# A change to a kernel

A Trainium2 kernel in raw Bass. Each change is traced through the code before it is run; then its result is given, and at the end why.

## The inputs

The reference program's inputs, by name, type and shape:

~~~text
x: float32 [2048, 128]
adj: int32 [2048, 2048]
L0_gnn_W: float32 [128, 128]
L0_gnn_b_W: float32 [128]
L0_gnn_a_vec: float32 [256]
L0_gnn_b_a: float32 [1]
L0_ffn_Wr: float32 [128, 64]
L0_ffn_br: float32 [64]
L0_ffn_W1: float32 [64, 128, 256]
L0_ffn_b1: float32 [64, 256]
L0_ffn_W2: float32 [64, 256, 128]
L0_ffn_b2: float32 [64, 128]
~~~

## The kernel

This version passes the check below. Parts that the changes do not touch are left out, as marked.

~~~python
from contextlib import ExitStack
import concourse.bass as bass
from concourse import mybir
def build(nc, x, adj, weights, biases, w1, b1, w2, b2, out):
    F32, BF16, I32, U32 = mybir.dt.float32, mybir.dt.bfloat16, mybir.dt.int32, mybir.dt.uint32
    ALU, ACT = mybir.AluOpType, mybir.ActivationFunctionType
    AX = mybir.AxisListType
    P = 128
    N, D = x.shape
    T = N // P
    E = b2.shape[0]
    HID = w2.shape[2] * P
    HB = HID // P
    TOPK = 2
    GRP = 4
    START = [0, 4, 8, 11, 14, T]
    NG = len(START) - 1
    SIZE = [START[q + 1] - START[q] for q in range(NG)]
    SLOT = [0, GRP, 0, 3, 6]
    COUNTED = 3
    TURNED = [7, 11, 14, T, T + 2]
    CHOSEN = [9, 13, 15, T + 1, T + 3]
# ... lines 23 to 50 stand in the diff
            def carve(width, *dims):
                view = arena[:, at[0]:at[0] + width]
                at[0] += width
                return view
            return carve
        carve = carver([HEAD * HID])
        trow = carve(N)
        pen = carve(N).bitcast(BF16).rearrange("p (s n) -> p s n", s=2)
        adj_r = carve(2 * N).bitcast(BF16).rearrange("p (s n) -> p s n", s=4)
        low_r = carve(2 * N).rearrange("p (s n) -> p s n", s=2)
        z_r = carve(3 * N).rearrange("p (s n) -> p s n", s=3)
        pt_r = carve(2 * T * P).rearrange("p (s t i) -> p s t i", s=2, t=T)
        h = carve(T * (D + 2)).rearrange("p (t d) -> p t d", t=T)
        carve = carver([0])
        w1_all = carve(RING * HID)
        w1s = w1_all.rearrange("p (e h) -> p e h", e=RING)
# ... lines 67 to 89 stand in the diff
        before = sb("before", [P, P], BF16)
        upto = sb("upto", [P, P], BF16)
        ones = sb("ones", [P, P], BF16)
        iota_p = sb("iota_p", [P, P])
# ... lines 94 to 111 stand in the diff
        r_slot, r_hot = (sb(f"r_{k}", [E, TAB]) for k in ("slot", "hot"))
        b1_s = sb("b1_s", [E, HID])
        pidx_i = sb("pidx_i", [P, 1], I32)
        pidx = sb("pidx", [P, 1])
        ids = sb("ids", [P, T, TOPK], I32)
        expo = sb("expo", [P, T])
        wts = sb("wts", [P, 2 * D + E + 4])
        w_s, wt_s, wr_s = wts[:, 0:D], wts[:, D:2 * D + 1], wts[:, 2 * D + 1:2 * D + 1 + E]
        a_s, bw_c = wts[:, 2 * D + 1 + E:2 * D + 3 + E], wts[:, 2 * D + 3 + E:2 * D + 4 + E]
        a_sum = sb("a_sum", [P, 1])
        bss = sb("bss", [P, D + 1 + E])
        hbias, br_s = bss[:, 0:D + 1], bss[:, D + 1:D + 1 + E]
        b2_s = sb("b2_s", [TOPK * E, D])
# ... lines 125 to 136 left out
        idxf = sb("idxf", [P, T, TOPK])
        hot = sb("hot", [P, TOPK, 2 * GRP, E])
# ... lines 139 to 141 left out
        rk = sb("rk", [P, TOPK, GRP, E])
        rank = sb("rank", [P, TOPK, GRP])
        posf = sb("posf", [P, TOPK, GRP])
        pos = sb("pos", [P, T, TOPK], I32)
        gd = sb("gd", [P, GRP])
        ge = sb("ge", [P, GRP])
        gs = sb("gs", [P, GRP])
        gate = sb("gate", [P, TOPK, T])
# ... lines 150 to 156 stand in the diff
        d_w2 = sem("d_w2")
        d_late1 = [sem(f"d_late1_{i}") for i in range((E - RING) // LATE)]
# ... lines 159 to 164 stand in the diff
        s_stat = sem("s_stat")
        s_rstd = sem("s_rstd")
# ... lines 167 to 210 left out
        s_tp = sem("s_tp")
        s_tab = sem("s_tab")
        s_edge = sem("s_edge")
        s_num = sem("s_num")
        s_mark = sem("s_mark")
        s_frac = sem("s_frac")
# ... lines 217 to 219 left out
        s_above = sem("s_above")
        s_gidx = sem("s_gidx")
        s_mask = sem("s_mask")
        s_zero = sem("s_zero")
        s_tri = sem("s_tri")
        e_g = [sem(f"e_g{i}") for i in range(UG)]
        e_w = sem("e_w")
        e_xt = sem("e_xt")
        e_xts = sem("e_xts")
# ... lines 229 to 233 left out
        e_gated = sem("e_gated")
        e_put = sem("e_put")
# ... lines 236 to 241 left out
        def hp(p, b):
            return bank[2 * (p % 2) + b][:, 0:P]
# ... lines 244 to 250 stand in the diff
            return low_r[:, t % 2, :]
# ... lines 252 to 263 stand in the diff
            for c in range(4):
                sp.dma_start(xs[:, 4 * c:4 * c + 4, :], xt[:, 4 * c:4 * c + 4, :]).then_inc(d_x[c], 16)
            for t in range(8, T):
                sp.wait_ge(s_lk, t - 3)
                e0, ne = (t - 8) * (RING // 8), RING // 8
                sp.dma_start(w2s[:, e0:e0 + ne, :, :], w2[:, e0:e0 + ne, :, :]).then_inc(d_w2, 16)
            for c in range(RING // HEAD):
                if c == 1:
                    sp.wait_ge(s_z, T)
                if c == RING // HEAD - 1:
# ... lines 274 to 276 left out
            for c in range((E - RING) // LATE):
                e0, u0 = RING + c * LATE, c * LATE
                done = NB + u0 + LATE - 1
                sp.wait_ge(e_w, done)
                sp.dma_start(w1s[:, u0:u0 + LATE, :], w1[:, e0:e0 + LATE, :]).then_inc(d_late1[c], 16)
# ... lines 282 to 288 stand in the diff
            for c in range(4):
                sp.wait_ge(s_f2, c + 1)
# ... lines 291 to 293 left out
        def _(pool):
            def link(ins, n=[0]):
                n[0] += 1
                ins.then_inc(s_pl, 1)
                pool.wait_ge(s_pl, n[0])
# ... lines 299 to 303 left out
            link(pool.memset(ident[:, :], 0.0))
            pool.affine_select(out=ident[:, :], in_=ident[:, :], compare_op=ALU.not_equal, fill=1.0,
                               base=0, pattern=[[-1, P]], channel_multiplier=1).then_inc(s_const, 1)
            pool.memset(h[:, :, D + 1:D + 2], 1.0).then_inc(s_pool, 1)
            link(pool.memset(ones[:, :], 1.0))
            pool.affine_select(out=before[:, :], in_=ones[:, :], compare_op=ALU.is_gt, fill=0.0,
                               base=0, pattern=[[1, P]], channel_multiplier=-1).then_inc(s_pool, 1)
            pool.affine_select(out=upto[:, :], in_=ones[:, :], compare_op=ALU.is_ge, fill=0.0,
                               base=0, pattern=[[1, P]], channel_multiplier=-1).then_inc(s_pool, 1)
            pool.iota(iota_i[:, :], pattern=[[1, P]], base=0, channel_multiplier=0)
            pool.iota(ids[:, :, :], pattern=[[1, T], [N, TOPK]], base=0, channel_multiplier=T)
            link(pool.iota(pidx_i[:, :], pattern=[[1, 1]], base=0, channel_multiplier=1))
            pool.tensor_copy(iota_p[:, :], iota_i[:, :])
            pool.tensor_copy(pidx[:, :], pidx_i[:, :])
            pool.memset(cnt[:, 0, :], 0.0).then_inc(s_pool, 1)
            for c in range(4):
                pool.wait_ge(s_stat, c + 1)
                ct = slice(4 * c, 4 * c + 4)
                pool.tensor_tensor(rstd[:, ct], ve[:, ct], expo[:, ct], ALU.pow).then_inc(s_rstd, 1)
                load(c)
            def rstd_of(t):
                pool.wait_ge(s_mv2, t + 1)
                pool.tensor_scalar(ve2[:, t:t + 1], mv2[:, t, 1:2], EPS, None, ALU.add).then_inc(s_ve2, 1)
# ... lines 327 to 329 left out
                pool.tensor_scalar(nm2[:, t:t + 1], mv2[:, t, 0:1], rstd2[:, t:t + 1], -1.0, ALU.mult, ALU.mult).then_inc(s_nm2, 1)
            def counts(q):
# ... lines 332 to 334 left out
                for g in range(SIZE[q] - 1):
                    link(pool.tensor_tensor(cnt_t[:, g % 2, :], acc, b[:, g, :], ALU.add))
                    acc = cnt_t[:, g % 2, :]
                pool.tensor_tensor(cnt[:, q + 1, :], acc, b[:, SIZE[q] - 1, :], ALU.add).then_inc(s_cnt, 1)
            def place(q, t):
                pool.wait_ge(s_pos, q + 1)
                for k in range(TOPK):
# ... lines 342 to 372 stand in the diff
                    rstd_of(s - 3)
                if s + 5 < T:
                    load(s + 5)
                for q in range(NG):
                    if s == CHOSEN[q] and q < COUNTED:
                        counts(q)
# ... lines 379 to 399 stand in the diff
            act.dma_start(wts[:, :], weights).then_inc(d_small, 16)
            act.dma_start(bss[:, :], biases.to_broadcast([P, D + 1 + E])).then_inc(d_small, 16)
# ... lines 402 to 407 stand in the diff
            for b in range(4):
                act.wait_ge(s_tr, b + 1)
                act.activation(trow[:, 512 * b:512 * b + 512], bank[b][:, :], ACT.Copy, scale=-1.0).then_inc(s_trs, 1)
            def scores(t):
# ... lines 412 to 414 left out
                act.activation(r8[:, t:t + 1], tneg[:, t:t + 1], ACT.Relu, bias=s8[:, t:t + 1], scale=SLOPE - 1.0).then_inc(s_rv, 1)
                act.wait_ge(s_rv, t + 1)
                act.activation(c_lo[:, t:t + 1], tneg[:, t:t + 1], ACT.Identity, bias=r8[:, t:t + 1], scale=-SLOPE).then_inc(s_lo, 1)
                act.wait_ge(s_lo, t + 1)
                act.activation(low(t), z_r[:, t % 3, :], ACT.Identity, bias=c_lo[:, t:t + 1], scale=SLOPE).then_inc(s_low, 1)
            def evac(t):
                for b in range(4):
# ... lines 422 to 424 left out
                    act.activation(pt_r[:, t % 2, CB * b:CB * b + CB, :].rearrange("p c i -> p (c i)"),
                                   bank[b][:, :], ACT.Exp, scale=-1.0).then_inc(s_ea, 1)
            def norm(t):
                act.wait_ge(s_nm2, t + 1)
                act.activation(rows_out[:, t, :, 0:D],
                               xs[:, t, :].rearrange("p (k d) -> p k d", k=1).to_broadcast([P, TOPK, D]),
                               ACT.Identity, bias=nm2[:, t:t + 1], scale=rstd2[:, t:t + 1]).then_inc(s_row, 1)
            def route_a(q):
                act.wait_ge(s_x2t, q + 1)
                n = SIZE[q] * P
                act.activation(x2T[:, 0:n], M0[:, 0:n], ACT.Copy).then_inc(s_x2s, 1)
            def route_b(q):
                n = SIZE[q]
                act.wait_ge(s_gd, q + 1)
                act.activation(ge[:, 0:n], gd[:, 0:n], ACT.Exp).then_inc(s_ge, 1)
            for s in range(T + 4):
                if s < T:
                    scores(s)
                if 4 <= s <= T:
                    norm(s - 4)
                if 1 <= s <= T:
                    evac(s - 1)
                if T <= s < T + 3:
                    norm(s - 3)
                for q in range(NG):
                    if s == TURNED[q]:
# ... lines 451 to 464 stand in the diff
            def fetch(p):
                if RING <= p < E and (p - RING) % LATE == 0:
# ... lines 467 to 473 stand in the diff
            slots = load_words(act, "act_u", 1, 0, WORDS)
            for p in range(UW - 1):
                fetch(p)
            act.wait_ge(s_b1, 1)
            x_evac(0)
# ... lines 479 to 486 stand in the diff
                act.wait_ge(s_ct, q + 1)
                act.activation(combT[:, START[q] * P:START[q + 1] * P], bank[q][:, 0:SIZE[q] * P], ACT.Copy).then_inc(s_cts, 1)
        @block.vector
        def _(dve):
            chain = [0]
            def link(ins):
                chain[0] += 1
                ins.then_inc(s_dve, 1)
                dve.wait_ge(s_dve, chain[0])
            def stats(c):
# ... lines 497 to 499 left out
                link(ins)
                for t in range(4 * c, 4 * c + 4):
                    ins = dve.bn_aggr(mv[:, t, :], st[:, t, :])
                link(ins)
                dve.tensor_scalar(ve[:, 4 * c:4 * c + 4], mv[:, 4 * c:4 * c + 4, 1], EPS, None, ALU.add).then_inc(s_stat, 1)
            def scale(c):
                dve.wait_ge(s_rstd, c + 1)
                for t in range(4 * c, 4 * c + 4):
                    ins = dve.tensor_scalar(xh[:, t, :], xs[:, t, :], mv[:, t, 0:1], rstd[:, t:t + 1], ALU.subtract, ALU.mult)
                ins.then_inc(s_norm, 1)
            def h_evac(c):
                dve.wait_ge(s_h, c + 1)
                dve.tensor_tensor(h[:, 2 * c:2 * c + 2, 0:D + 1],
# ... lines 513 to 518 stand in the diff
            dve.tensor_copy(a2rep[:, :], a_s[:, 1:2].to_broadcast([P, P]))
            dve.tensor_copy(bwrep[:, :], bw_c[:, 0:1].to_broadcast([P, P]))
            dve.tensor_tensor(a_sum[:, :], a_s[:, 0:1], a_s[:, 1:2], ALU.add).then_inc(s_prep, 1)
            scale(0)
            stats(2)
            scale(1)
            stats(3)
            dve.wait_ge(s_wa, 1)
            dve.tensor_copy(a2w[:, :], bank[4][:, 0:P])
            dve.tensor_copy(wt_s[:, D:D + 1], bank[5][:, 0:1])
            dve.tensor_tensor(hbias[:, D:D + 1], bank[6][:, 0:1], hbias[:, D:D + 1], ALU.add).then_inc(s_was, 1)
            def penalty(t):
# ... lines 531 to 533 left out
                dve.tensor_scalar(pen[:, t % 2, :], adj_r[:, t % 4, :], 0, PENALTY, ALU.is_le, ALU.mult).then_inc(s_pen, 1)
            def scores(t):
# ... lines 536 to 540 left out
                dve.tensor_tensor_reduce(out=z_r[:, t % 3, :], in0=pen[:, t % 2, :], in1=trow[:, :], scale=1.0,
                                         scalar=HIGHEST, op0=ALU.add, op1=ALU.min, accum_out=tneg[:, t:t + 1]).then_inc(s_z, 1)
            def leaky(t):
                dve.wait_ge(s_low, t + 1)
                z = z_r[:, t % 3, :]
                dve.scalar_tensor_tensor(z, z, tneg[:, t:t + 1], low(t), ALU.subtract, ALU.min).then_inc(s_lk, 1)
            def residual(t):
                dve.wait_ge(s_o, t + 1)
                dve.reciprocal(rinv[:, t:t + 1], OB[t % 2][:, D + 1:D + 2]).then_inc(s_ri, 1)
                dve.wait_ge(s_ri, t + 1)
                dve.scalar_tensor_tensor(xs[:, t, :], OB[t % 2][:, 0:D], rinv[:, t:t + 1], xs[:, t, :],
                                         ALU.mult, ALU.add).then_inc(s_x1, 1)
# ... lines 553 to 556 left out
            def top2(q):
                n = SIZE[q]
                dve.wait_ge(s_lgp, q + 1)
                dve.tensor_tensor(lg[:, 0:n, :], M0[:, 0:n * E].rearrange("p (g e) -> p g e", g=n),
                                  br_s[:, :].rearrange("p (g e) -> p g e", g=1).to_broadcast([P, n, E]), ALU.add).then_inc(s_lg, 1)
# ... lines 562 to 564 left out
                link(ins)
                dve.tensor_tensor(gd[:, 0:n], top8[:, 0:n, 1], top8[:, 0:n, 0], ALU.subtract).then_inc(s_gd, 1)
                for g in range(n):
                    ins = dve.max_index(idx8[:, g, :], top8[:, g, :], lg[:, g, :])
                link(ins)
                rows = slice(START[q], START[q + 1])
                link(dve.tensor_copy(idxf[:, rows, :], idx8[:, 0:n, 0:TOPK]))
                if q >= 2:
                    dve.wait_ge(s_cnt, min(q - 1, 2))
                for k in range(TOPK):
                    ins = dve.tensor_tensor(hot[:, k, kept(q), :],
                                            iota_e[:, :].rearrange("p (g e) -> p g e", g=1).to_broadcast([P, n, E]),
                                            idxf[:, rows, k:k + 1].to_broadcast([P, n, E]), ALU.is_equal)
                link(ins)
                dve.tensor_tensor(both[:, kept(q), :], hot[:, 0, kept(q), :], hot[:, 1, kept(q), :], ALU.add).then_inc(s_both, 1)
            def place(q):
                n = SIZE[q]
                rows = slice(START[q], START[q + 1])
                dve.wait_ge(s_ge, q + 1)
                link(dve.tensor_scalar(gs[:, 0:n], ge[:, 0:n], 1.0, None, ALU.add))
                link(dve.reciprocal(gate[:, 0, rows], gs[:, 0:n]))
                dve.tensor_tensor(gate[:, 1, rows], ge[:, 0:n], gate[:, 0, rows], ALU.mult).then_inc(s_gate, 1)
                dve.wait_ge(s_rk, q + 1)
                for k in range(TOPK):
                    ins = dve.tensor_tensor(rk[:, k, 0:n, :], M1[:, 0:n * E].rearrange("p (g e) -> p g e", g=n),
# ... lines 590 to 599 stand in the diff
                dve.wait_ge(s_b2, q + 1)
                xq = xs[:, START[q]:START[q + 1], :].rearrange("p g d -> p (g d)")
                dve.tensor_tensor(xq, xq, bank[q][:, 0:SIZE[q] * P], ALU.add).then_inc(s_base, 1)
            scale(2)
            h_evac(0)
            h_evac(1)
            scale(3)
# ... lines 607 to 611 left out
                h_evac(c)
            dve.wait_ge(s_hs, 8)
# ... lines 614 to 619 stand in the diff
                if s + 1 < T:
                    penalty(s + 1)
# ... lines 622 to 625 left out
                for q in range(NG):
                    if s == CHOSEN[q]:
                        top2(q)
# ... lines 629 to 648 stand in the diff
            dve.tensor_scalar(r_blk[0:E, :], pair_of, last_e, None, ALU.is_gt)
            dve.tensor_scalar(r_slot[:, :], pair_of, last_e, turn_e[:, :], ALU.is_gt, ALU.mult).then_inc(s_step, 1)
            dve.wait_ge(s_step, 1)
            dve.tensor_scalar(r_lo[0:E, :], pair_of, last_e, side_e, ALU.is_gt, ALU.mult)
# ... lines 653 to 667 stand in the diff
                dve.tensor_scalar(hT[:, p % UH, 1, :], hp(p, 1), b1p[:, 1, p:p + 1], 0.0, ALU.add, ALU.max).then_inc(e_hb, 1)
            def gather(p, b):
                dve.wait_ge(e_y, p + 1)
                if p:
                    dve.wait_ge(e_acc, p)
                y = y_all[:, bass.ds(b, 1), :].rearrange("p b d -> p (b d)")
                dve.scalar_tensor_tensor(y, yp(p), mask[:, p:p + 1], y, ALU.mult, ALU.add).then_inc(e_acc, 1)
            dve.wait_ge(s_zero, 2)
            dve.wait_ge(s_tab, 1)
            blocks = load_words(dve, "dve_b", 0, 0, WORDS)
            dve.wait_ge(s_b1, 1)
            relu(0)
            relu(1)
# ... lines 681 to 692 stand in the diff
                dve.wait_ge(d_z[c], 16)
                if c == 0:
                    dve.wait_ge(s_base, NG)
                for k, done in enumerate((s_f1, s_f2)):
                    ct = slice(4 * c, 4 * c + 4)
                    dve.tensor_tensor(xs[:, ct, :], zl[:, k, ct, :], xs[:, ct, :], ALU.add).then_inc(done, 1)
                    dve.wait_ge(done, c + 1)
        @block.tensor
        def _(pe):
            pe.wait_ge(s_prep, 1)
            pe.matmul(bank[4][:, 0:P], w_s[:, :], a2rep[:, :], start=True, stop=True)
            pe.matmul(bank[5][:, 0:1], w_s[:, :], a_s[:, 0:1], start=True, stop=True)
            pe.matmul(bank[6][:, 0:1], bwrep[:, :], a_sum[:, :], start=True, stop=True).then_inc(s_wa, 1)
            pe.wait_ge(s_const, 1)
            def turn_x(b):
                pe.wait_ge(s_norm, b + 1)
                for c in range(CB):
                    ins = pe.transpose(bank[b][:, P * c:P * c + P], xh[:, CB * b + c, :], ident[:, :])
                ins.then_inc(s_xT, 1)
            def scores_row(b):
                pe.wait_ge(s_xTs, b + 1)
                pe.matmul(bank[b][:, :], a2w[:, :], xhT[:, 512 * b:512 * b + 512], start=True, stop=True).then_inc(s_tr, 1)
            def project(b):
                pe.wait_ge(s_xTs, b + 1)
                for c in (2 * b, 2 * b + 1):
                    if c >= 4:
                        pe.wait_ge(s_hs, c - 3)
                    for j in range(2):
                        t = 2 * c + j
                        ins = pe.matmul(bank[4 + c % 4][:, j * (D + 1):(j + 1) * (D + 1)], xhT[:, P * t:P * t + P],
# ... lines 723 to 748 left out
            def attend(t):
                if t >= 2:
                    pe.wait_ge(s_x1, t - 1)
                for j in range(T):
# ... lines 753 to 757 left out
                    ins = pe.matmul(OB[t % 2][:, 0:D + 2], pt_r[:, t % 2, j, :], h[:, j, :], start=(j == 0), stop=(j == T - 1))
                ins.then_inc(s_o, 1)
            def route_a(q):
# ... lines 761 to 763 left out
                for g in range(SIZE[q]):
                    ins = pe.transpose(M0[:, P * g:P * g + P], rows_out[:, START[q] + g, 0, 0:D], ident[:, :])
                ins.then_inc(s_x2t, 1)
            def route_b(q):
                pe.wait_ge(s_x2s, q + 1)
                for g in range(SIZE[q]):
                    ins = pe.matmul(M0[:, E * g:E * g + E], x2T[:, P * g:P * g + P], wr_s[:, :], start=True, stop=True)
# ... lines 771 to 774 left out
            def route_c(q):
# ... lines 776 to 779 left out
                for g in range(SIZE[q]):
                    rows = [(before, both[:, SLOT[q] + g, :])]
                    rows += [(ones, c) for c in earlier(q)]
                    rows += [(ones, both[:, SLOT[q] + j, :]) for j in range(g)]
                    for n, (lt, r) in enumerate(rows):
                        ins = pe.matmul(M1[:, E * g:E * g + E], lt[:, :], r, start=(n == 0), stop=(n == len(rows) - 1))
                ins.then_inc(s_rk, 1)
            for s in range(T + 3):
# ... lines 788 to 794 left out
                for q in range(NG):
                    if q < 2 and s == TURNED[q] - 1:
                        route_a(q)
                    if q != NG - 2 and s == TURNED[q] - (0 if q < 2 else 1 if q == 2 else 0):
# ... lines 799 to 821 stand in the diff
            pe.matmul(sides[:, 0:TAB], side[:, :], r_lo[:, :], start=True, stop=True)
            pe.matmul(sides[:, P:P + TAB], side[:, :], r_hi[:, :], start=True, stop=False)
            pe.matmul(sides[:, P:P + TAB], wide[:, :], r_blk[0:E, :], start=False, stop=True).then_inc(s_tp, 1)
# ... lines 825 to 849 stand in the diff
                    pe.wait_ge(e_acc, p - UY + 1)
                for b in range(HB):
                    ins = pe.matmul(yp(p), hT[:, p % UH, b, :], w2s[:, bass.ds(u, 1), b, :].rearrange("p e d -> p (e d)"),
                                    start=(b == 0), stop=(b == HB - 1))
# ... lines 854 to 856 left out
            HALF = WORDS // 2
            blocks = load_words(pe, "pe_b", 0, 0, WORDS)
            slots = load_words(pe, "pe_u", 1, 0, HALF)
# ... lines 860 to 872 stand in the diff
                    up(p + 2)
                down(p)
            pe.wait_ge(e_acc, PAIRS)
            for q in range(NG):
                pe.wait_ge(s_comb, 1)
                for g in range(SIZE[q]):
                    ins = pe.transpose(bank[q][:, P * g:P * g + P], comb[:, START[q] + g, :, :].rearrange("p k e -> p (k e)"), ident[:, :])
                ins.then_inc(s_ct, 1)
            for q in range(NG):
                pe.wait_ge(s_cts, q + 1)
                for g in range(SIZE[q]):
                    t = START[q] + g
                    ins = pe.matmul(bank[q][:, P * g:P * g + P], combT[:, P * t:P * t + P], b2_s[:, :], start=True, stop=True)
                ins.then_inc(s_b2, 1)
def kernel(**inputs):
# ... lines 888 to 905 left out
    aps = [nc.dram_tensor(f"in_{k}", v.shape, mybir.dt.from_np(v.dtype), kind="ExternalInput").ap() for k, v in arrays.items()]
    out = nc.dram_tensor("out", a["x"].shape, mybir.dt.float32, kind="ExternalOutput").ap()
# ... lines 908 to 910 left out
~~~

## The check

Each version is built for the chip and then run in the instruction-level simulator with its race detector on. The run must end, and the outputs must be finite and agree with the reference within bounds. A version can fail by a data race, a semaphore race, a deadlock, NaN or inf, wrong values, a read of memory that it has not written, or a refusal by the build. The simulator fills memory that was never written with NaN and refuses most reads of bytes that still belong to an earlier tile.

## Change 1, to the kernel above

~~~diff
--- before.py
+++ after.py
@@ -23,28 +23,32 @@
     CB = 4
     ROW = D + 2
     ID_COL, GATE_COL = D, D + 1
-    NB = TOPK * N // P
+    NB = TOPK * N // P + 1
+    NG2 = (NB + 1) // 2
+    STRIDE = N + 2
+    DUMP = TOPK * N
     PAIRS = NB + E - 1
     UH, UY, UG = 4, 2, 8
     UW, RING, LATE = 4, 48, 4
     PACK = 4
     WORDS = -(-PAIRS // PACK)
     TAB = PACK * WORDS
-    assert TOPK * E == P and TAB <= P and NB <= 32 and E <= 64
+    assert TOPK * E == P and TAB <= P and NB <= 64 and E <= 64
     EPS = 1e-5
     SLOPE = 0.2
     PENALTY = 2.0 ** 53
     HIGHEST = 3.0e38
     MAGIC = 1.5 * 2.0 ** 23
     ROUND = (P - 1) / (2.0 * P)
+    AHEAD = 4
     ctx = ExitStack()
     with ctx:
         def sb(name, shape, dt=F32):
             return ctx.enter_context(nc.sbuf_tensor(name, shape, dt))
         def sem(name):
             return ctx.enter_context(nc.semaphore(name))
-        table = nc.dram_tensor("table", (E * N, ROW), I32, kind="Internal").ap()
-        result = nc.dram_tensor("result", (TOPK * N, D), F32, kind="Internal").ap()
+        table = nc.dram_tensor("table", (E * STRIDE + TOPK * P, ROW), I32, kind="Internal").ap()
+        result = nc.dram_tensor("result", (DUMP + 1, D), F32, kind="Internal").ap()
         HEAD = 8
         arena = sb("arena", [P, HEAD * HID + 12 * N + 2 * T])
         def carver(at):
@@ -67,23 +71,26 @@
         combT = w1_all[:, 0:N]
         w1u = carve(UW * HID).rearrange("p (u h) -> p u h", u=UW)
         y_all = carve(NB * D).rearrange("p (b d) -> p b d", b=NB)
-        xT_all = carve(NB * P)
+        xT_all = carve(NG2 * 2 * P)
         hT = carve(UH * HB * P).rearrange("p (u b i) -> p u b i", u=UH, b=HB)
         b1p = carve(HB * TAB).rearrange("p (b i) -> p b i", b=HB)
         words = carve(2 * WORDS).bitcast(I32).rearrange("p (k i) -> p k i", k=2)[0:1, :, :]
         above, mask = (carve(TAB) for _ in range(2))
-        w_later, w_here, w_done = (carve(NB)[0:E, :] for _ in range(3))
+        w_later, w_here = (carve(NG2)[0:E, :] for _ in range(2))
+        w_done = carve(NB)[0:E, :]
         in_block = carve(P)[0:E, :]
-        gidx = carve(NB).bitcast(I32)
+        gidx = carve(NG2).bitcast(I32)
+        slot_id = carve(2 * NG2).bitcast(I32)
+        slot_gate = carve(2 * NG2)
         rtab = carve(NB).bitcast(I32)[0:1, :]
         comb = carve(T * TOPK * E).rearrange("p (t k e) -> p t k e", t=T, k=TOPK)
-        zl = xT_all.rearrange("p (k t d) -> p k t d", k=TOPK, t=T)
+        zl = xT_all[:, 0:TOPK * T * D].rearrange("p (k t d) -> p k t d", k=TOPK, t=T)
         xh, xhT = z_r[:, 1, :].rearrange("p (t d) -> p t d", t=T), z_r[:, 2, :]
         s8 = sb("s8", [P, T])
         xs = sb("xs", [P, T, D])
         w2s = sb("w2s", [P, RING, HB, D])
-        rows_out = sb("rows_out", [P, T, TOPK, ROW])
-        rows_in = rows_out[:, :, :, :].rearrange("p t k w -> p (t k) w")
+        rows_in = sb("rows_in", [P, NG2, 2, ROW])
+        rows_out = rows_in[:, 0:T, :, :]
         x2T = sb("x2T", [P, GRP * P])
         a2rep, bwrep, a2w = (x2T[:, k * P:(k + 1) * P] for k in range(3))
         ident = sb("ident", [P, P])
@@ -94,18 +101,23 @@
         iota_i = sb("iota_i", [P, P], I32)
         iota_e, iota_b = iota_p[:, 0:E], iota_p[:, 0:NB]
         ones_f = sb("ones_f", [E, P])
-        before_f = sb("before_f", [E + 1, E])
-        upto_f = sb("upto_f", [E + 1, E])
-        steps_i = sb("steps_i", [P, TAB + 2 * NB], I32)
-        steps = sb("steps", [P, TAB + 2 * NB])
-        pair_of, block_at, slot_at = steps[0:E, 0:TAB], steps[0:E, TAB:TAB + NB], steps[:, TAB + NB:TAB + 2 * NB]
+        before_f, upto_f, upto_h = (sb(f"{k}_f", [E + 1, E]) for k in ("before", "upto", "upto_half"))
+        steps_i = sb("steps_i", [P, TAB + NB + NG2], I32)
+        steps = sb("steps", [P, TAB + NB + NG2])
+        pair_of, block_at, slot_at = steps[0:E, 0:TAB], steps[0:E, TAB:TAB + NB], steps[:, TAB + NB:TAB + NB + NG2]
         part = sb("part", [E, P])
         side = sb("side", [E + 1, P])
         wide = sb("wide", [E, P])
-        radix = sb("radix", [E + 1, 2 * PACK])
+        radix = sb("radix", [E + 1, PACK])
+        half = sb("half", [1, 1])
+        padrow = sb("padrow", [P, ROW])
+        first_row = sb("first_row", [E, 1])
+        pad_at = sb("pad_at", [E, 1], I32)
+        sidx = sb("sidx", [P, 1])
+        halves = sb("halves", [E, 1])
         turn_e = sb("turn_e", [E, 1])
         edge = sb("edge", [E + 1, 1])
-        mark = sb("mark", [E, 2])
+        mark = sb("mark", [E, 3])
         frac = sb("frac", [E, 1])
         num = sb("num", [E, 3])
         r_lo, r_hi, r_blk = (sb(f"r_{k}", [E + 1, TAB]) for k in ("lo", "hi", "blk"))
@@ -150,7 +162,7 @@
         nm2 = sb("nm2", [P, T])
         bank = [ctx.enter_context(nc.psum_tensor(f"bank{i}", [P, 512], F32)) for i in range(8)]
         OB, M0, M1 = bank[4:6], bank[6], bank[7]
-        ends, coded, sides, b1_at = bank[0][0:E, 0:2], bank[4][0:1, 0:2 * WORDS], bank[5], bank[3][:, 0:HB * TAB]
+        ends, coded, sides, b1_at = bank[0][0:E, 0:3], bank[4][0:1, 0:2 * WORDS], bank[5], bank[3][:, 0:HB * TAB]
         d_x = [sem(f"d_x{i}") for i in range(4)]
         d_small = sem("d_small")
         d_w1 = sem("d_w1")
@@ -159,6 +171,12 @@
         d_late2 = [sem(f"d_late2_{i}") for i in range((E - RING) // LATE)]
         d_adj = [sem(f"d_adj{i}") for i in range(4)]
         d_put = sem("d_put")
+        d_tail = sem("d_tail")
+        s_set = sem("s_set")
+        s_rows = sem("s_rows")
+        s_pad = sem("s_pad")
+        s_half = sem("s_half")
+        s_ids = sem("s_ids")
         s_const = sem("s_const")
         s_pool = sem("s_pool")
         s_prep = sem("s_prep")
@@ -244,7 +262,7 @@
         def yp(p):
             return bank[4 + p % UY][:, 0:D]
         def xp(b):
-            return bank[6 + b % 2][:, 0:P]
+            return bank[6 + b % 2][:, 0:2 * P]
         def kept(q):
             return slice(SLOT[q], SLOT[q] + SIZE[q])
         def low(t):
@@ -252,12 +270,14 @@
         def load_words(engine, name, k, i0, i1):
             regs = [engine.alloc_register(f"{name}{i}") for i in range(i0, i1)]
             engine.load(regs, words[0:1, k, i0:i1])
-            return [engine.snap(r, min_val=0, max_val=(32, 64)[k] ** PACK - 1) for r in regs]
-        def block_of(engine, regs, p):
-            return engine.snap(regs[p // PACK] // 32 ** (p % PACK) % 32, min_val=0, max_val=NB - 1)
-        def slot_of(engine, regs, p):
-            return nc.s_assert_within(regs[p // PACK] // 64 ** (p % PACK) % 64, 0, RING - 1,
-                                      skip_runtime_bounds_check_because="slots are below RING by construction")
+            return [engine.snap(r, min_val=0, max_val=64 ** PACK - 1) for r in regs]
+        def field(regs, p, most):
+            return nc.s_assert_within(regs[p // PACK] // 64 ** (p % PACK) % 64, 0, most,
+                                      skip_runtime_bounds_check_because="the table's numbers are in range by construction")
+        def block_of(regs, p):
+            return field(regs, p, NB - 1)
+        def slot_of(regs, p):
+            return field(regs, p, RING - 1)
         @block.sync
         def _(sp):
             xt = x.rearrange("(t p) d -> p t d", p=P)
@@ -282,7 +302,7 @@
                 sp.wait_ge(e_y, done)
                 sp.dma_start(w2s[:, u0:u0 + LATE, :, :], w2[:, e0:e0 + LATE, :, :]).then_inc(d_late2[c], 16)
             sp.wait_ge(e_put, 16 * NB)
-            zt = result.rearrange("(k p t) d -> p k t d", k=TOPK, p=P)
+            zt = result[0:DUMP, :].rearrange("(k p t) d -> p k t d", k=TOPK, p=P)
             for c in range(4):
                 sp.dma_start(zl[:, :, 4 * c:4 * c + 4, :], zt[:, :, 4 * c:4 * c + 4, :]).then_inc(d_z[c], 16)
             ot = out.rearrange("(t p) d -> p t d", p=P)
@@ -342,31 +362,18 @@
                     pool.indirect_dma_start(table[:, :], bass.IndirectOffsetOnAxis(pos[:, t, k:k + 1], 0),
                                             rows_out[:, t, k, :].bitcast(I32), None).then_inc(d_put, 16)
             load(4)
-            pool.memset(ones_f[:, :], 1.0)
             pool.tensor_copy(before_f[0:E, :], before[0:E, 0:E])
             pool.tensor_copy(upto_f[0:E, :], upto[0:E, 0:E])
-            pool.memset(side[0:E, :], 1.0)
-            pool.memset(wide[:, :], float(P))
-            for j in range(PACK):
-                pool.memset(radix[0:E, j:j + 1], -(32.0 ** j))
-                pool.memset(radix[0:E, PACK + j:PACK + j + 1], 64.0 ** j)
+            pool.tensor_scalar(upto_h[0:E, :], upto[0:E, 0:E], 0.5, None, ALU.mult)
             pool.tensor_scalar(part[:, :], iota_p[0:E, :], -1.0 / P, ROUND, ALU.mult, ALU.add)
-            pool.memset(turn_e[:, :], 1.0)
+            pool.tensor_scalar(first_row[:, :], pidx[0:E, :], float(STRIDE), -0.5, ALU.mult, ALU.add)
+            pool.memset(turn_e[:, :], -1.0)
             pool.iota(steps_i[:, 0:TAB], pattern=[[1, TAB]], base=int(MAGIC), channel_multiplier=-1)
             pool.iota(steps_i[:, TAB:TAB + NB], pattern=[[1, NB]], base=int(MAGIC), channel_multiplier=0)
-            link(pool.iota(steps_i[:, TAB + NB:TAB + 2 * NB], pattern=[[P, NB]], base=0, channel_multiplier=1))
-            pool.affine_select(out=turn_e[:, :], in_=turn_e[:, :], compare_op=ALU.not_equal, fill=1.0 - RING,
+            link(pool.iota(steps_i[:, TAB + NB:TAB + NB + NG2], pattern=[[P, NG2]], base=0, channel_multiplier=1))
+            pool.affine_select(out=turn_e[:, :], in_=turn_e[:, :], compare_op=ALU.not_equal, fill=RING - 1.0,
                                base=1 - RING, pattern=[[1, 1]], channel_multiplier=1)
-            link(pool.tensor_copy(steps[:, :], steps_i[:, :]))
-            pool.memset(before_f[E:E + 1, :], 1.0)
-            pool.memset(upto_f[E:E + 1, :], 1.0)
-            pool.memset(edge[E:E + 1, :], -ROUND)
-            pool.memset(side[E:E + 1, :], -float(P))
-            for j in range(PACK):
-                pool.memset(radix[E:E + 1, j:j + 1], 32.0 ** j)
-            for into in (r_lo, r_hi, r_blk):
-                ins = pool.tensor_copy(into[E:E + 1, :], iota_p[E:E + 1, 0:TAB])
-            ins.then_inc(s_tri, 1)
+            pool.tensor_copy(steps[:, :], steps_i[:, :]).then_inc(s_tri, 1)
             pool.wait_ge(s_tri, 1)
             for s in range(T + 5):
                 if 0 <= s - 3 < T:
@@ -379,21 +386,30 @@
                     for j in range(SIZE[q]):
                         if s == CHOSEN[q] + 1 + (j if q == 0 else j // 2 if q == 1 else 0):
                             place(q, START[q] + j)
+            pool.wait_ge(s_set, 1)
+            pool.wait_ge(s_pad, 1)
+            pool.indirect_dma_start(table[:, :], bass.IndirectOffsetOnAxis(pad_at[:, 0:1], 0),
+                                    padrow[0:E, :].bitcast(I32), None).then_inc(d_put, 16)
             pool.wait_ge(s_gidx, 1)
-            pool.wait_ge(d_put, 16 * TOPK * T)
-            for b in range(NB):
-                if b >= UG:
-                    pool.wait_ge(e_g[b % UG], 16 * (b // UG))
-                pool.indirect_dma_start(rows_in[:, b, :].bitcast(I32), None, table[:, :],
-                                        bass.IndirectOffsetOnAxis(gidx[:, b:b + 1], 0)).then_inc(e_g[b % UG], 16)
+            pool.wait_ge(d_tail, 32)
+            pool.wait_ge(d_put, 16 * (TOPK * T + 1))
+            two_rows = table.rearrange("(r two) w -> r (two w)", two=2)
+            for g in range(NG2):
+                if g >= UG:
+                    pool.wait_ge(e_g[g % UG], 16 * (g // UG))
+                if g >= AHEAD:
+                    pool.wait_ge(e_xt, g - AHEAD + 1)
+                pool.indirect_dma_start(rows_in[:, g, :, :].rearrange("p j w -> p (j w)").bitcast(I32), None, two_rows,
+                                        bass.IndirectOffsetOnAxis(gidx[:, g:g + 1], 0)).then_inc(e_g[g % UG], 16)
             pool.wait_ge(s_tab, 1)
+            pool.wait_ge(s_ids, 1)
             for b in range(NB):
                 pairs_through = pool.value_load(rtab[:, b:b + 1], min_val=1, max_val=PAIRS)
                 pool.wait_ge(e_acc, pairs_through)
                 pool.nop(nofuse=True)
-                pool.tensor_scalar(y_all[:, b, :], y_all[:, b, :], rows_in[:, b, GATE_COL:GATE_COL + 1], None, ALU.mult).then_inc(e_gated, 1)
+                pool.tensor_scalar(y_all[:, b, :], y_all[:, b, :], slot_gate[:, b:b + 1], None, ALU.mult).then_inc(e_gated, 1)
                 pool.wait_ge(e_gated, b + 1)
-                pool.indirect_dma_start(result[:, :], bass.IndirectOffsetOnAxis(rows_in[:, b, ID_COL:ID_COL + 1].bitcast(I32), 0),
+                pool.indirect_dma_start(result[:, :], bass.IndirectOffsetOnAxis(slot_id[:, b:b + 1], 0),
                                         y_all[:, b, :], None).then_inc(e_put, 16)
         @block.scalar
         def _(act):
@@ -402,6 +418,9 @@
             for k in range(TOPK):
                 act.dma_start(b2_s[k * E:(k + 1) * E, :], b2).then_inc(d_small, 16)
             act.dma_start(b1_s[:, :], b1).then_inc(d_small, 16)
+            act.wait_ge(s_set, 1)
+            for k in range(TOPK):
+                act.dma_start(table[E * STRIDE + k * P:E * STRIDE + (k + 1) * P, :], padrow[:, :].bitcast(I32)).then_inc(d_tail, 16)
             for b in range(4):
                 act.wait_ge(s_xT, b + 1)
                 act.activation(xhT[:, 512 * b:512 * b + 512], bank[b][:, :], ACT.Copy).then_inc(s_xTs, 1)
@@ -451,14 +470,15 @@
                         route_a(q)
                     if s == CHOSEN[q]:
                         route_b(q)
-            for k in range(2):
-                act.activation(y_all[:, 16 * k:16 * k + 16, :],
-                               ident[:, :].rearrange("p (b d) -> p b d", b=1).to_broadcast([P, 16, D]), ACT.Copy, scale=0.0).then_inc(s_zero, 1)
+            for b0, b1_ in ((0, 16), (16, NB)):
+                act.activation(y_all[:, b0:b1_, :],
+                               ident[:, :].rearrange("p (b d) -> p b d", b=1).to_broadcast([P, b1_ - b0, D]), ACT.Copy, scale=0.0).then_inc(s_zero, 1)
             act.wait_ge(s_tp, 6)
             act.activation(b1p[:, :, :], b1_at.rearrange("p (b i) -> p b i", b=HB), ACT.Copy).then_inc(s_b1, 1)
-            def x_evac(b):
-                act.wait_ge(e_xt, b + 1)
-                act.activation(xT_all[:, P * b:P * b + P], xp(b), ACT.Copy).then_inc(e_xts, 1)
+            def x_evac(g):
+                act.wait_ge(e_xt, g + 1)
+                act.activation(xT_all[:, 2 * P * g:2 * P * g + 2 * P].rearrange("p (h j i) -> p h j i", h=2, j=2),
+                               xp(g).rearrange("p (j h i) -> p h j i", h=2, j=2), ACT.Copy).then_inc(e_xts, 1)
             def relu(p):
                 act.wait_ge(e_h, p + 1)
                 act.activation(hT[:, p % UH, 0, :], hp(p, 0), ACT.Relu, bias=b1p[:, 0, p:p + 1]).then_inc(e_ha, 1)
@@ -467,7 +487,7 @@
                     act.wait_ge(d_late1[(p - RING) // LATE], 16)
                 if p >= UW:
                     act.wait_ge(e_h, p - UW + 1)
-                u = slot_of(act, slots, p)
+                u = slot_of(slots, p)
                 act.activation(w1u[:, p % UW, :], w1s[:, bass.ds(u, 1), :].rearrange("p e h -> p (e h)"), ACT.Copy).then_inc(e_w, 1)
             act.wait_ge(d_w1, 16 * (RING // HEAD))
             act.wait_ge(s_tab, 1)
@@ -479,8 +499,8 @@
             x_evac(1)
             for p in range(PAIRS):
                 relu(p)
-                if p + 2 < NB:
-                    x_evac(p + 2)
+                if p % 2 == 0 and p // 2 + 2 < NG2:
+                    x_evac(p // 2 + 2)
                 if p + UW - 1 < PAIRS:
                     fetch(p + UW - 1)
             for q in range(NG):
@@ -513,6 +533,21 @@
                                   bank[4 + c % 4][:, 0:2 * (D + 1)].rearrange("p (t d) -> p t d", t=2),
                                   hbias[:, :].rearrange("p (t d) -> p t d", t=1).to_broadcast([P, 2, D + 1]),
                                   ALU.add).then_inc(s_hs, 1)
+            dve.memset(ones_f[:, :], 1.0)
+            dve.memset(wide[:, :], float(P))
+            dve.memset(side[0:E, :], 1.0)
+            dve.memset(side[E:E + 1, :], -float(P))
+            for j in range(PACK):
+                dve.memset(radix[0:E, j:j + 1], -(64.0 ** j))
+                dve.memset(radix[E:E + 1, j:j + 1], 64.0 ** j)
+            dve.memset(before_f[E:E + 1, :], 2.0 - P)
+            dve.memset(upto_f[E:E + 1, :], 2.0 - P)
+            dve.memset(upto_h[E:E + 1, :], 1.0 - P)
+            dve.memset(edge[E:E + 1, :], 0.5 / P)
+            dve.memset(half[:, :], 0.5)
+            dve.memset(padrow[:, 0:ID_COL], 0.0)
+            dve.memset(padrow[:, GATE_COL:GATE_COL + 1], 0.0)
+            dve.memset(padrow[:, ID_COL:ID_COL + 1], float(DUMP)).then_inc(s_set, 1)
             stats(0)
             stats(1)
             dve.wait_ge(d_small, 16 * 5)
@@ -590,10 +625,10 @@
                                             hot[:, k, kept(q), :], ALU.mult)
                 link(ins)
                 link(dve.tensor_reduce(rank[:, :, 0:n], rk[:, :, 0:n, :], AX.X, ALU.add))
-                link(dve.scalar_tensor_tensor(posf[:, :, 0:n], idxf[:, rows, :].rearrange("p g k -> p k g"), float(N),
+                link(dve.scalar_tensor_tensor(posf[:, :, 0:n], idxf[:, rows, :].rearrange("p g k -> p k g"), float(STRIDE),
                                               rank[:, :, 0:n], ALU.mult, ALU.add))
                 dve.wait_ge(s_gate, q + 1)
-                dve.tensor_copy(rows_out[:, rows, :, ID_COL].bitcast(I32), ids[:, rows, :])
+                dve.tensor_copy(rows_out[:, rows, :, ID_COL], ids[:, rows, :])
                 dve.tensor_copy(rows_out[:, rows, :, GATE_COL], gate[:, :, rows].rearrange("p k g -> p g k"))
                 dve.tensor_copy(pos[:, rows, :].rearrange("p g k -> p k g"), posf[:, :, 0:n]).then_inc(s_pos, 1)
             def base(q):
@@ -614,6 +649,11 @@
             dve.tensor_scalar(s8[:, :], h[:, :, D], 1.0 - SLOPE, None, ALU.mult).then_inc(s_s8, 1)
             scores(0)
             dve.wait_ge(s_pool, 4)
+            dve.tensor_scalar(sidx[0:P // 2, :], pidx[0:P // 2, :], 2.0, None, ALU.mult)
+            dve.tensor_scalar(sidx[P // 2:P, :], pidx[P // 2:P, :], 2.0, 1.0 - P, ALU.mult, ALU.add)
+            for into in (r_lo, r_hi, r_blk):
+                ins = dve.tensor_copy(into[E:E + 1, :], iota_p[E:E + 1, 0:TAB])
+            ins.then_inc(s_rows, 1)
             for s in range(1, T + 5):
                 if s < T:
                     scores(s)
@@ -629,20 +669,24 @@
                     if s == CHOSEN[q] + 1:
                         place(q)
             c_e, side_e, w_e = (num[:, k:k + 1] for k in range(3))
-            first_e, last_e = mark[:, 0:1], mark[:, 1:2]
+            first_e, last_e, last_g = (mark[:, k:k + 1] for k in range(3))
             dve.wait_ge(s_tri, 1)
+            dve.wait_ge(s_rows, 1)
             dve.wait_ge(s_tp, 1)
-            dve.tensor_scalar(edge[0:E, :], M0[0:E, 0:1], 1.0 / P, None, ALU.mult).then_inc(s_edge, 1)
-            dve.tensor_copy(c_e, M0[0:E, 0:1])
-            dve.tensor_scalar(side_e, M0[0:E, 0:1], float(P), None, ALU.add)
-            dve.tensor_scalar(w_e, M0[0:E, 0:1], -1.0, float(N), ALU.mult, ALU.add).then_inc(s_num, 1)
+            dve.tensor_scalar(halves[:, :], M0[0:E, 0:1], 0.5, MAGIC, ALU.mult, ALU.add).then_inc(s_half, 1)
+            dve.tensor_scalar(pad_at[:, :], M0[0:E, 0:1], first_row[:, :], None, ALU.add).then_inc(s_pad, 1)
+            dve.wait_ge(s_half, 1)
+            dve.tensor_scalar(edge[0:E, :], halves[:, :], MAGIC, 2.0 / P, ALU.subtract, ALU.mult).then_inc(s_edge, 1)
+            dve.tensor_scalar(c_e, halves[:, :], 2.0, -2.0 * MAGIC, ALU.mult, ALU.add)
+            dve.tensor_scalar(side_e, halves[:, :], 2.0, P - 2.0 * MAGIC, ALU.mult, ALU.add)
+            dve.tensor_scalar(w_e, halves[:, :], -1.0, MAGIC + STRIDE // 2, ALU.mult, ALU.add).then_inc(s_num, 1)
             dve.wait_ge(s_tp, 2)
-            dve.tensor_scalar(mark[:, :], ends, MAGIC, MAGIC + NB - 1, ALU.add, ALU.min).then_inc(s_mark, 1)
+            dve.tensor_scalar(mark[:, :], ends, MAGIC, None, ALU.add).then_inc(s_mark, 1)
             dve.wait_ge(s_mark, 1)
             dve.wait_ge(s_num, 1)
-            dve.scalar_tensor_tensor(frac[:, :], last_e, MAGIC, ends[:, 1:2], ALU.subtract, ALU.subtract).then_inc(s_frac, 1)
-            dve.tensor_scalar(w_later, block_at, last_e, w_e, ALU.is_gt, ALU.mult)
-            dve.tensor_scalar(w_here, block_at, last_e, w_e, ALU.is_equal, ALU.mult)
+            dve.scalar_tensor_tensor(frac[:, :], last_g, MAGIC, ends[:, 2:3], ALU.subtract, ALU.subtract).then_inc(s_frac, 1)
+            dve.tensor_scalar(w_later, block_at[:, 0:NG2], last_g, w_e, ALU.is_gt, ALU.mult)
+            dve.tensor_scalar(w_here, block_at[:, 0:NG2], last_g, w_e, ALU.is_equal, ALU.mult)
             dve.tensor_scalar(w_done, block_at, last_e, None, ALU.is_ge)
             dve.wait_ge(s_frac, 1)
             dve.tensor_scalar(in_block, part[:, :], frac[:, :], None, ALU.is_le).then_inc(s_where, 1)
@@ -653,15 +697,15 @@
             dve.tensor_scalar(r_hi[0:E, :], pair_of, first_e, c_e, ALU.is_ge, ALU.mult)
             dve.scalar_tensor_tensor(r_hot[:, :], pair_of, first_e, r_blk[0:E, :], ALU.is_ge, ALU.subtract).then_inc(s_step, 1)
             dve.wait_ge(s_tp, 3)
-            dve.tensor_tensor(gidx, M1[:, 0:NB], slot_at, ALU.add).then_inc(s_gidx, 1)
-            dve.scalar_tensor_tensor(rtab, iota_b[0:1, :], 1.0, M1[0:1, NB:2 * NB], ALU.add, ALU.add)
+            dve.tensor_tensor(gidx, M1[:, 0:NG2], slot_at, ALU.add).then_inc(s_gidx, 1)
+            dve.scalar_tensor_tensor(rtab, iota_b[0:1, :], 1.0, M1[0:1, P:P + NB], ALU.add, ALU.add)
             dve.wait_ge(s_tp, 4)
             dve.tensor_copy(words, coded.rearrange("p (k i) -> p k i", k=2)).then_inc(s_tab, 1)
             dve.wait_ge(s_tp, 5)
             lo, hi = (sides[:, k * P:k * P + TAB] for k in range(2))
-            dve.tensor_scalar(above, lo, pidx[:, :], None, ALU.is_le).then_inc(s_above, 1)
+            dve.tensor_scalar(above, lo, sidx[:, :], None, ALU.is_le).then_inc(s_above, 1)
             dve.wait_ge(s_above, 1)
-            dve.scalar_tensor_tensor(mask, hi, pidx[:, :], above, ALU.is_gt, ALU.mult).then_inc(s_mask, 1)
+            dve.scalar_tensor_tensor(mask, hi, sidx[:, :], above, ALU.is_gt, ALU.mult).then_inc(s_mask, 1)
             dve.wait_ge(s_mask, 1)
             def relu(p):
                 dve.wait_ge(e_h, p + 1)
@@ -681,12 +725,21 @@
             for p in range(PAIRS):
                 if p + 2 < PAIRS:
                     relu(p + 2)
-                gather(p, block_of(dve, blocks, p))
+                gather(p, block_of(blocks, p))
                 if p < T:
                     for k in range(TOPK):
                         ins = dve.tensor_scalar(comb[:, p, k, :], iota_e, idxf[:, p, k:k + 1], gate[:, k, p:p + 1], ALU.is_equal, ALU.mult)
                     if p == T - 1:
                         ins.then_inc(s_comb, 1)
+                if p == NB:
+                    dve.wait_ge(e_xt, NG2)
+                if NB <= p < NB + 4:
+                    u, j = (p - NB) // 2, (p - NB) % 2
+                    at, to = slice(u * P // 2, (u + 1) * P // 2), slice(j * P // 2, (j + 1) * P // 2)
+                    dve.tensor_copy(slot_id[to, u:2 * NG2:2], rows_in[at, :, j, ID_COL])
+                    ins = dve.tensor_copy(slot_gate[to, u:2 * NG2:2], rows_in[at, :, j, GATE_COL])
+                    if p == NB + 3:
+                        ins.then_inc(s_ids, 1)
             for q in range(NG):
                 base(q)
             for c in range(4):
@@ -799,23 +852,26 @@
                         route_b(q)
                     if s == CHOSEN[q] - 1:
                         route_c(q)
+            pe.wait_ge(s_set, 1)
+            pe.wait_ge(s_rows, 1)
             total = earlier(NG)
             for n, c in enumerate(total):
-                ins = pe.matmul(M0[0:E, 0:1], c, ones[:, 0:1], start=(n == 0), stop=(n == len(total) - 1))
-            ins.then_inc(s_tp, 1)
+                pe.matmul(M0[0:E, 0:1], c, ones[:, 0:1], start=(n == 0), stop=False)
+            pe.matmul(M0[0:E, 0:1], ones_f[0:1, 0:E], half[:, :], start=False, stop=True).then_inc(s_tp, 1)
             pe.wait_ge(s_tri, 1)
             pe.wait_ge(s_edge, 1)
             pe.matmul(ends[:, 0:1], before_f[:, :], edge[:, :], start=True, stop=True)
-            pe.matmul(ends[:, 1:2], upto_f[:, :], edge[:, :], start=True, stop=True).then_inc(s_tp, 1)
+            pe.matmul(ends[:, 1:2], upto_f[:, :], edge[:, :], start=True, stop=True)
+            pe.matmul(ends[:, 2:3], upto_h[:, :], edge[:, :], start=True, stop=True).then_inc(s_tp, 1)
             pe.wait_ge(s_where, 1)
-            pe.matmul(M1[:, 0:NB], ones_f[:, :], w_later, start=True, stop=False)
-            pe.matmul(M1[:, 0:NB], in_block, w_here, start=False, stop=True)
-            pe.matmul(M1[0:1, NB:2 * NB], ones_f[0:E - 1, 0:1], w_done[0:E - 1, :], start=True, stop=True).then_inc(s_tp, 1)
+            pe.matmul(M1[:, 0:NG2], ones_f[:, :], w_later, start=True, stop=False)
+            pe.matmul(M1[:, 0:NG2], in_block, w_here, start=False, stop=True)
+            pe.matmul(M1[0:1, P:P + NB], ones_f[0:E - 1, 0:1], w_done[0:E - 1, :], start=True, stop=True).then_inc(s_tp, 1)
             pe.wait_ge(s_step, 1)
             for j in range(PACK):
                 pe.matmul(coded[:, 0:WORDS], radix[:, j:j + 1], r_blk[:, j:TAB:PACK], start=(j == 0), stop=(j == PACK - 1))
             for j in range(PACK):
-                ins = pe.matmul(coded[:, WORDS:2 * WORDS], radix[0:E, PACK + j:PACK + j + 1], r_slot[:, j:TAB:PACK],
+                ins = pe.matmul(coded[:, WORDS:2 * WORDS], radix[0:E, j:j + 1], r_slot[:, j:TAB:PACK],
                                 start=(j == 0), stop=(j == PACK - 1))
             ins.then_inc(s_tp, 1)
             pe.wait_ge(s_step, 2)
@@ -825,25 +881,27 @@
             for b in range(HB):
                 ins = pe.matmul(b1_at[:, b * TAB:(b + 1) * TAB], b1_s[:, b * P:(b + 1) * P], r_hot[:, :], start=True, stop=True)
             ins.then_inc(s_tp, 1)
-            def take(b):
-                pe.wait_ge(e_g[b % UG], 16 * (b // UG + 1))
-                if b >= 2:
-                    pe.wait_ge(e_xts, b - 1)
-                pe.transpose(xp(b), rows_in[:, b, 0:D], ident[:, :]).then_inc(e_xt, 1)
+            def take(g):
+                pe.wait_ge(e_g[g % UG], 16 * (g // UG + 1))
+                if g >= 2:
+                    pe.wait_ge(e_xts, g - 1)
+                for j in range(2):
+                    ins = pe.transpose(xp(g)[:, j * P:(j + 1) * P], rows_in[:, g, j, 0:D], ident[:, :])
+                ins.then_inc(e_xt, 1)
             def up(p):
                 pe.wait_ge(e_w, p + 1)
-                pe.wait_ge(e_xts, min(p, NB - 1) + 1)
+                pe.wait_ge(e_xts, min(p, NB - 1) // 2 + 1)
                 if p >= 2:
                     pe.wait_ge(e_ha, p - 1)
                     pe.wait_ge(e_hb, p - 1)
-                column = block_of(pe, blocks, p) * P
+                column = block_of(blocks, p) * P
                 for b in range(HB):
                     ins = pe.matmul(hp(p, b), w1u[:, p % UW, P * b:P * b + P], xT_all[:, bass.ds(column, P)], start=True, stop=True)
                 ins.then_inc(e_h, 1)
             def down(p):
                 if RING <= p < E and (p - RING) % LATE == 0:
                     pe.wait_ge(d_late2[(p - RING) // LATE], 16)
-                u = slot_of(pe, slots, p)
+                u = slot_of(slots, p)
                 pe.wait_ge(e_ha, p + 1)
                 pe.wait_ge(e_hb, p + 1)
                 if p >= UY:
@@ -860,13 +918,12 @@
             take(0)
             take(1)
             up(0)
-            take(2)
             up(1)
             pe.wait_ge(s_mask, 1)
             pe.wait_ge(s_b1, 1)
             for p in range(PAIRS):
-                if p + 3 < NB:
-                    take(p + 3)
+                if p % 2 == 0 and p // 2 + 2 < NG2:
+                    take(p // 2 + 2)
                 if p == PACK * HALF:
                     slots += load_words(pe, "pe_u", 1, HALF, WORDS)
                 if p + 2 < PAIRS:
~~~

### Trace

1. Hunks, in order. With `N=2048, T=16, D=128, E=64` and `HID=256` (two `relu` halves):
- Constants: `NB=33, NG2=17, STRIDE=2050, DUMP=4096, PAIRS=96, WORDS=24, TAB=96, AHEAD=4`.
- `table` gains 2 rows per expert and a 256-row tail; `result` gains row 4096.
- Arena carves grow; `slot_id`, `slot_gate` are new; `rows_in` is `[P,17,2,130]` and `rows_out` a view of it.
- New small tensors (`upto_h, half, padrow, first_row, pad_at, sidx, halves`); `ends` has 3 columns in bank 0.
- Six new semaphores; `xp` is 256 columns of bank 6/7; both word tables use radix 64.
- Sync: `zt` reads rows `0:DUMP`.
- Pool: memsets removed, pad scatter, 17 two-row gathers, final scatter by `slot_id`.
- Act: tail DMAs, zeroing 33 blocks, permuting `x_evac`.
- DVE: memsets, float ids, `sidx`, table arithmetic, slot copies.
- PE: a `half` matmul, third `ends` column, `take(g)`, new `e_xts` counts.

2. Space. The arena holds 2048+24576+32 = 26656 words. The second carving sums to 12288+1024+4224+4352+1024+192+48+192+34+33+128+17+68+33+2048 = 25705, which fits. `y_all` now ends at 17536, still inside `z_r` (14336 to 20480). The small tables start at 23344, inside `pt_r` (20480 to 24576). Other SBUF growth is about 2 KiB; the full total cannot be formed from the printed lines.

3. Moved constants. Is each written before its first read? `s_set` rides on the last DVE memset. PE has `pe.wait_ge(s_set, 1)`, and act and pool wait on it before reading `padrow`. Row `E` of `r_lo, r_hi, r_blk` is copied after `dve.wait_ge(s_pool, 4)` and guarded by `s_rows` on PE and DVE; `sidx` precedes that increment. Pool's `first_row` reads `pidx`: pool waits for `s_stat` 3, which follows `scale(0)`, which waits for `s_rstd` 1, raised by a pool instruction later than the `pidx` copy. `turn_e` and the iotas sit before the `link`. All covered.

4. Counts. `M0` holds c+0.5. `halves` is round(c/2+0.25): c=64 gives 32, c=65 gives 33. `pad_at` = c+0.5+2050e-0.5 = 2050e+c, at most offset 2048, below `STRIDE`, and never a placed row. `edge, c_e, side_e, w_e` follow `dve.wait_ge(s_half, 1)`. Values near `2*MAGIC` are even, so exact in fp32.

5. The dropped clamp. Can a block exceed 32? `ends[:,1]` = S/128 - 63/128 with S even: S=128k rounds to k, S=128k-2 to k-1, so it is floor(S/128). The total S lies in 4096 to 4160, so the last block is 32 = `NB-1`, and the last pair is 63+32 = 95. Words stay below 64^4 = 2^24. The negative `radix` times the sign-flipped `turn_e` restores +1 and -47. No overflow.

6. Gather indices. `ends[:,2]` = H/128 - 127/256 gives floor(H/128), H counting row pairs. `gidx` = slot + sum of (1025 - halves) over finished experts. The last slot is 2175 and H is at least 2048, so the highest index is 64·1025+127, the last pair of the tail. The tail is written before `pool.wait_ge(d_tail, 32)`. An odd count's second row is the pad row, and `d_put` reaches 16·33 = 528, the sum of 32 placements and one pad DMA. That wait also frees `rows_out` for overwriting. No unwritten row is read.

7. Layout. Gather g, partition 64h+i, row j is slot 256g+128h+2i+j. `x_evac` puts it in block 2g+h at column 64j+i. `sidx` gives 2q for q<64 and 2q-127 above: q=64 gives 1, q=127 gives 127. The copies `slot_id[to, u:2 * NG2:2]` from `rows_in[at, :, j, ID_COL]` take 17 columns each, start at partition 0 or 64, and have one SBUF input. They follow `dve.wait_ge(e_xt, NG2)`, which implies all gathers landed; pool reads them after `s_ids`. Consistent.

8. Progress. Gather 4 waits for `e_xt` 1, gather 16 for 13. PE runs `take(2)` at p=0, `take(9)` at p=14, `take(16)` at p=28, each needing `e_xts` g-1, raised by act at p=2g-8 or before the loop. `up(4)` needs `e_xts` 3, given after `relu(0)`; `up(95)` needs 17, the total. DVE's wait for `e_xt` 17 comes at p=33, after PE's p=28 needed only smaller `e_acc` values. Late weights: `done` = 36+u0 covers expert u0+3's last pair u0+35, before the first use at 48+u0. No cycle.

9. PSUM. `take(g)` reuses bank 6+g%2 only after `e_xts` g-1. `take(0)` overwrites `M0` after a gather that follows `pool.wait_ge(s_pad, 1)`. The wait ahead of `load_words` on PE, which would order `take(1)` after the `rtab` read of `M1`, is in lines left out. The three `ends` matmuls are single groups, so cleared bits cost nothing.

10. The final scatter. `dve.memset(padrow[:, ID_COL:ID_COL + 1], float(DUMP))` gives every pad slot and every tail slot the same id, 4096. The loop issues `pool.indirect_dma_start(result[:, :], bass.IndirectOffsetOnAxis(slot_id[:, b:b + 1], 0), y_all[:, b, :], None).then_inc(e_put, 16)` for b = 0 to 32. Are two writes of row 4096 ordered? Between trips stand only `pool.wait_ge(e_acc, pairs_through)` and `pool.wait_ge(e_gated, b + 1)`; the only wait on `e_put` is sync's, for 528. Block 32 holds 4224-S tail slots, at least 64, all aimed at row 4096. Every expert with an odd count adds a pad slot, and with 64 experts several fall in blocks 0 to 31. The Trainium skill, "DMA: Bandwidth & Descriptors", states that two DMAs on one queue are not ordered without a wait on the first one's completion semaphore, and that scatter indices must be unique within one DMA. Both are broken at row 4096. Earlier each id occurred once. The data are zeros (gate 0) and `zt` excludes the row, so values are unharmed, but these are unordered writes to the same DRAM bytes.

11. Weighing. Steps 2 to 9 close on space, first writes, indices, layout and progress. The fault left is step 10: no semaphore orders the scatters that share `result[DUMP]`, on any schedule, once two blocks hold pad slots. How the detector treats indirect destinations, the Trainium skill does not say; if it ignores them the outputs should agree and the version passes, and a refusal of repeated indices is a lesser possibility. The forecast is a data race on row 4096 of `result`, at the second scatter that carries a pad slot.

Verdict before the run: it fails with a data race (chance of passing: 35 in 100).

### Result

The version failed with a data race.

~~~text
RaceCondition: Single-core race (core 0)
WRITE(result) without proper synchronization with prior op WRITE(result) that updates e_put to 16, but this WRITE only waited on e_put >= 0. Both are SDMA packets (numbered per (queue, engine) ring, over the whole run, in the order their producers registered them): prior is packet #66 on SWDGE queue 0 (qPoolDynamic) engine 11; current is packet #67 on SWDGE queue 0 (qPoolDynamic) engine 13: different SDMA engines of one queue, and nothing but a waited semaphore orders packets across engines. Remedy: wait the earlier DMA's semaphore before issuing the later one, or keep every packet of one dest [cut]
Prior Instruction I-509 :  PL DMACopy out=[dt.float32@result_set:[[128, 4097], [1, 128]]] in=[dt.float32@arena_set+13312:[[26656, 128], [1, 128]], dt.int32@arena_set+23556:[[26656, 128], [1, 1]], R[Pool_last_index_507]] queue=qPoolDynamic mode=Copy oob_is_err=True cce_op=AluOpType.bypass single_packet=False ant_dge_precooked=False  update:S[e_put]+=16
Current Instruction I-525 :  PL DMACopy out=[dt.float32@result_set:[[128, 4097], [1, 128]]] in=[dt.float32@arena_set+13440:[[26656, 128], [1, 128]], dt.int32@arena_set+23557:[[26656, 128], [1, 1]], R[Pool_last_index_523]] queue=qPoolDynamic mode=Copy oob_is_err=True cce_op=AluOpType.bypass single_packet=False ant_dge_precooked=False  update:S[e_put]+=16
~~~

## Trying a fix

Step 10 found it: I-509 and I-525 are scatters b = 0 and 1, packets #66 and #67 on engines 11 and 13, both writing `result[DUMP]` with no `e_put` wait. Separate dump rows also remove repeats inside one DMA, which a wait cannot; the message's remedy is cut.

~~~diff
--- before.py
+++ after.py
@@ -49,5 +49,5 @@
             return ctx.enter_context(nc.semaphore(name))
         table = nc.dram_tensor("table", (E * STRIDE + TOPK * P, ROW), I32, kind="Internal").ap()
-        result = nc.dram_tensor("result", (DUMP + 1, D), F32, kind="Internal").ap()
+        result = nc.dram_tensor("result", (DUMP + E + P, D), F32, kind="Internal").ap()
         HEAD = 8
         arena = sb("arena", [P, HEAD * HID + 12 * N + 2 * T])
@@ -111,5 +111,5 @@
         radix = sb("radix", [E + 1, PACK])
         half = sb("half", [1, 1])
-        padrow = sb("padrow", [P, ROW])
+        padrow = sb("padrow", [P, 2, ROW])
         first_row = sb("first_row", [E, 1])
         pad_at = sb("pad_at", [E, 1], I32)
@@ -390,5 +390,5 @@
             pool.wait_ge(s_pad, 1)
             pool.indirect_dma_start(table[:, :], bass.IndirectOffsetOnAxis(pad_at[:, 0:1], 0),
-                                    padrow[0:E, :].bitcast(I32), None).then_inc(d_put, 16)
+                                    padrow[0:E, 0, :].bitcast(I32), None).then_inc(d_put, 16)
             pool.wait_ge(s_gidx, 1)
             pool.wait_ge(d_tail, 32)
@@ -421,5 +421,5 @@
             act.wait_ge(s_set, 1)
             for k in range(TOPK):
-                act.dma_start(table[E * STRIDE + k * P:E * STRIDE + (k + 1) * P, :], padrow[:, :].bitcast(I32)).then_inc(d_tail, 16)
+                act.dma_start(table[E * STRIDE + k * P:E * STRIDE + (k + 1) * P, :], padrow[:, 1, :].bitcast(I32)).then_inc(d_tail, 16)
             for b in range(4):
                 act.wait_ge(s_xT, b + 1)
@@ -546,7 +546,9 @@
             dve.memset(edge[E:E + 1, :], 0.5 / P)
             dve.memset(half[:, :], 0.5)
-            dve.memset(padrow[:, 0:ID_COL], 0.0)
-            dve.memset(padrow[:, GATE_COL:GATE_COL + 1], 0.0)
-            dve.memset(padrow[:, ID_COL:ID_COL + 1], float(DUMP)).then_inc(s_set, 1)
+            dve.memset(padrow[:, :, 0:ID_COL], 0.0)
+            dve.memset(padrow[:, :, GATE_COL:GATE_COL + 1], 0.0)
+            dve.wait_ge(s_pool, 4)
+            dve.tensor_scalar(padrow[:, 0, ID_COL:ID_COL + 1], pidx[:, :], float(DUMP), None, ALU.add)
+            dve.tensor_scalar(padrow[:, 1, ID_COL:ID_COL + 1], pidx[:, :], float(DUMP + E), None, ALU.add).then_inc(s_set, 1)
             stats(0)
             stats(1)
~~~

Pads take rows 4096 to 4159, tails 4160 to 4287. Of the tail, block 32 holds only rows among the first 128; their second copy falls in block 33, never scattered. So every scattered id is unique. The early `s_pool` wait precedes all `s_stat` waits printed for pool; a left-out wait there is a small risk, as are 520 more bytes per partition. Faults after the second scatter may still show. Chance of passing: 77 in 100.

The patched version passed the check.

The run confirms that distinct ids pass with no wait between the scatters; the patched version was not run on a chip. The patch cures the fault and keeps the padding. The vector engine now waits for `s_pool` 4 before `stats(0)`. Both tail copies carry ids 4160 to 4287, which is safe only while block 33 is not scattered. No hunk was tested alone.

## Why change 1 failed

The rule stands in the Trainium skill, "DMA: Bandwidth & Descriptors": when two DMAs write the same bytes, being on one queue does not order the two writes and is no substitute for a wait on the earlier one's completion semaphore before the later one is issued. The passing kernel had the same unwaited loop, protected by 4096 slots with 4096 distinct ids.

By the code only the checker objects (not run on a chip): the colliding writes carry gate-zeroed data, and `zt` reads only `result[0:DUMP, :]`.

The trace in hindsight. Step 10 decided it, by the real cause, and step 11 placed the race at the second scatter with a pad slot, which fits blocks 0 and 1.

Step 2 is false in "The small tables start at 23344": that is where `w_later` starts. `b1p` starts at 22912, `words` at 23104 and `above` at 23152, all still inside `pt_r`.

The message's 26656, 13312 and 23556 agree with the inferred shapes of step 1 and with the arena sums up to `slot_id`. Step 11's doubt is settled: the detector checks indirect destinations, and distinct ids pass without a wait. Step 10's second fault, repeated indices within one DMA, was not reported by itself and is absent from the patched version. Step 9's ordering of `take(1)` rested on left-out lines.

To carry over. When a change lets several DMAs write the same bytes, as padding slots with one dump row do, check that each later DMA is ordered after the earlier one's completion, as by a wait on its semaphore, or that their destinations are distinct. Within one indirect scatter no wait can help, so give every slot of it that writes, pads included, its own destination row.
